# First raw-Bass version of the fused 39-field embedding gather, three-layer CIN and top MLP, with hand-placed semaphores on all five engines

A Trainium2 kernel in raw Bass, reviewed for correctness before it was run.

## The reference

~~~python
import numpy as np
import jax
import jax.numpy as jnp
def _softmax(x, axis=-1):
    return jax.nn.softmax(x, axis=axis)
def _gelu(x):
    return jax.nn.gelu(x, approximate=True)
def _silu(x):
    return jax.nn.silu(x)
def _sigmoid(x):
    return jax.nn.sigmoid(x)
def _layernorm(x, axis=-1, eps=1e-05):
    m = jnp.mean(x, axis=axis, keepdims=True)
    v = jnp.var(x, axis=axis, keepdims=True)
    return (x - m) / jnp.sqrt(v + eps)
def _scatter_add(tgt, idx, src, axis=0):
    return tgt.at[idx].add(src)
def _segment_sum(src, seg, n):
    return jax.ops.segment_sum(src, seg, n)
kernel_name = 'mk_dlrm_tower_d1_rec_r8_5ebdfb'
def setup_inputs(seed: int=0):
    np.random.seed(seed)
    _w = jnp.asarray
    def _rec_inputs():
        import jax
        import jax.numpy as jnp
        _tk = jax.random.key(seed)
        dense_ctx = jax.random.normal(jax.random.fold_in(_tk, 190), (2048, 16), jnp.float32)
        ids = jnp.stack([jax.random.randint(jax.random.fold_in(_tk, 200 + f), (2048,), 0, v, jnp.int32) for f, v in enumerate([125000, 125000, 125000, 125000, 1250, 125000, 1250, 1000, 1000, 12500, 125000, 12500, 1000, 1250, 1000, 125000, 1000, 1250, 12500, 1250, 1250, 125000, 12500, 1000, 125000, 125000, 12500, 1250, 1250, 1000, 125000, 1000, 1250, 125000, 1000, 1000, 1250, 125000, 1250])], axis=1)
        tbl_0 = 0.05 * jax.random.normal(jax.random.fold_in(_tk, 500 + 0), (125000, 16), jnp.float32)
        tbl_1 = 0.05 * jax.random.normal(jax.random.fold_in(_tk, 500 + 1), (125000, 16), jnp.float32)
        tbl_2 = 0.05 * jax.random.normal(jax.random.fold_in(_tk, 500 + 2), (125000, 16), jnp.float32)
        tbl_3 = 0.05 * jax.random.normal(jax.random.fold_in(_tk, 500 + 3), (125000, 16), jnp.float32)
        tbl_4 = 0.05 * jax.random.normal(jax.random.fold_in(_tk, 500 + 4), (1250, 16), jnp.float32)
        tbl_5 = 0.05 * jax.random.normal(jax.random.fold_in(_tk, 500 + 5), (125000, 16), jnp.float32)
        tbl_6 = 0.05 * jax.random.normal(jax.random.fold_in(_tk, 500 + 6), (1250, 16), jnp.float32)
        tbl_7 = 0.05 * jax.random.normal(jax.random.fold_in(_tk, 500 + 7), (1000, 16), jnp.float32)
        tbl_8 = 0.05 * jax.random.normal(jax.random.fold_in(_tk, 500 + 8), (1000, 16), jnp.float32)
        tbl_9 = 0.05 * jax.random.normal(jax.random.fold_in(_tk, 500 + 9), (12500, 16), jnp.float32)
        tbl_10 = 0.05 * jax.random.normal(jax.random.fold_in(_tk, 500 + 10), (125000, 16), jnp.float32)
        tbl_11 = 0.05 * jax.random.normal(jax.random.fold_in(_tk, 500 + 11), (12500, 16), jnp.float32)
        tbl_12 = 0.05 * jax.random.normal(jax.random.fold_in(_tk, 500 + 12), (1000, 16), jnp.float32)
        tbl_13 = 0.05 * jax.random.normal(jax.random.fold_in(_tk, 500 + 13), (1250, 16), jnp.float32)
        tbl_14 = 0.05 * jax.random.normal(jax.random.fold_in(_tk, 500 + 14), (1000, 16), jnp.float32)
        tbl_15 = 0.05 * jax.random.normal(jax.random.fold_in(_tk, 500 + 15), (125000, 16), jnp.float32)
        tbl_16 = 0.05 * jax.random.normal(jax.random.fold_in(_tk, 500 + 16), (1000, 16), jnp.float32)
        tbl_17 = 0.05 * jax.random.normal(jax.random.fold_in(_tk, 500 + 17), (1250, 16), jnp.float32)
        tbl_18 = 0.05 * jax.random.normal(jax.random.fold_in(_tk, 500 + 18), (12500, 16), jnp.float32)
        tbl_19 = 0.05 * jax.random.normal(jax.random.fold_in(_tk, 500 + 19), (1250, 16), jnp.float32)
        tbl_20 = 0.05 * jax.random.normal(jax.random.fold_in(_tk, 500 + 20), (1250, 16), jnp.float32)
        tbl_21 = 0.05 * jax.random.normal(jax.random.fold_in(_tk, 500 + 21), (125000, 16), jnp.float32)
        tbl_22 = 0.05 * jax.random.normal(jax.random.fold_in(_tk, 500 + 22), (12500, 16), jnp.float32)
        tbl_23 = 0.05 * jax.random.normal(jax.random.fold_in(_tk, 500 + 23), (1000, 16), jnp.float32)
        tbl_24 = 0.05 * jax.random.normal(jax.random.fold_in(_tk, 500 + 24), (125000, 16), jnp.float32)
        tbl_25 = 0.05 * jax.random.normal(jax.random.fold_in(_tk, 500 + 25), (125000, 16), jnp.float32)
        tbl_26 = 0.05 * jax.random.normal(jax.random.fold_in(_tk, 500 + 26), (12500, 16), jnp.float32)
        tbl_27 = 0.05 * jax.random.normal(jax.random.fold_in(_tk, 500 + 27), (1250, 16), jnp.float32)
        tbl_28 = 0.05 * jax.random.normal(jax.random.fold_in(_tk, 500 + 28), (1250, 16), jnp.float32)
        tbl_29 = 0.05 * jax.random.normal(jax.random.fold_in(_tk, 500 + 29), (1000, 16), jnp.float32)
        tbl_30 = 0.05 * jax.random.normal(jax.random.fold_in(_tk, 500 + 30), (125000, 16), jnp.float32)
        tbl_31 = 0.05 * jax.random.normal(jax.random.fold_in(_tk, 500 + 31), (1000, 16), jnp.float32)
        tbl_32 = 0.05 * jax.random.normal(jax.random.fold_in(_tk, 500 + 32), (1250, 16), jnp.float32)
        tbl_33 = 0.05 * jax.random.normal(jax.random.fold_in(_tk, 500 + 33), (125000, 16), jnp.float32)
        tbl_34 = 0.05 * jax.random.normal(jax.random.fold_in(_tk, 500 + 34), (1000, 16), jnp.float32)
        tbl_35 = 0.05 * jax.random.normal(jax.random.fold_in(_tk, 500 + 35), (1000, 16), jnp.float32)
        tbl_36 = 0.05 * jax.random.normal(jax.random.fold_in(_tk, 500 + 36), (1250, 16), jnp.float32)
        tbl_37 = 0.05 * jax.random.normal(jax.random.fold_in(_tk, 500 + 37), (125000, 16), jnp.float32)
        tbl_38 = 0.05 * jax.random.normal(jax.random.fold_in(_tk, 500 + 38), (1250, 16), jnp.float32)
        _rk = jax.random.fold_in(_tk, 7)
        W_top1 = 0.0606339 * jax.random.normal(jax.random.fold_in(_tk, 801), (272, 512), jnp.float32)
        W_top2 = 0.0441942 * jax.random.normal(jax.random.fold_in(_tk, 802), (512, 256), jnp.float32)
        W_top3 = 0.0625 * jax.random.normal(jax.random.fold_in(_tk, 803), (256, 1), jnp.float32)
        b_top1 = jnp.zeros((512,), jnp.float32)
        b_top2 = jnp.zeros((256,), jnp.float32)
        return (dense_ctx, ids, tbl_0, tbl_1, tbl_2, tbl_3, tbl_4, tbl_5, tbl_6, tbl_7, tbl_8, tbl_9, tbl_10, tbl_11, tbl_12, tbl_13, tbl_14, tbl_15, tbl_16, tbl_17, tbl_18, tbl_19, tbl_20, tbl_21, tbl_22, tbl_23, tbl_24, tbl_25, tbl_26, tbl_27, tbl_28, tbl_29, tbl_30, tbl_31, tbl_32, tbl_33, tbl_34, tbl_35, tbl_36, tbl_37, tbl_38, W_top1, b_top1, W_top2, b_top2, W_top3)
    dense_ctx, ids, tbl_0, tbl_1, tbl_2, tbl_3, tbl_4, tbl_5, tbl_6, tbl_7, tbl_8, tbl_9, tbl_10, tbl_11, tbl_12, tbl_13, tbl_14, tbl_15, tbl_16, tbl_17, tbl_18, tbl_19, tbl_20, tbl_21, tbl_22, tbl_23, tbl_24, tbl_25, tbl_26, tbl_27, tbl_28, tbl_29, tbl_30, tbl_31, tbl_32, tbl_33, tbl_34, tbl_35, tbl_36, tbl_37, tbl_38, W_top1, b_top1, W_top2, b_top2, W_top3 = _rec_inputs()
    def _L0_rec_setup():
        import jax, jax.numpy as jnp
        import numpy as np
        LAYER_SIZES = [128, 128, 128]
        F0 = 39
        D = 16
        B = 256
        key = jax.random.key(seed)
        ks = jax.random.split(key, 4)
        field_nums = [F0, LAYER_SIZES[0] // 2, LAYER_SIZES[1] // 2]
        x = jax.random.normal(ks[0], (B, F0, D), dtype=jnp.float32)
        W0 = jax.random.normal(ks[1], (F0 * field_nums[0], LAYER_SIZES[0]), dtype=jnp.float32) * 0.05
        W1 = jax.random.normal(ks[2], (F0 * field_nums[1], LAYER_SIZES[1]), dtype=jnp.float32) * 0.05
        W2 = jax.random.normal(ks[3], (F0 * field_nums[2], LAYER_SIZES[2]), dtype=jnp.float32) * 0.05
        b0 = jnp.zeros((LAYER_SIZES[0],), jnp.float32)
        b1 = jnp.zeros((LAYER_SIZES[1],), jnp.float32)
        b2 = jnp.zeros((LAYER_SIZES[2],), jnp.float32)
        return {'x': x, 'W0': W0, 'W1': W1, 'W2': W2, 'b0': b0, 'b1': b1, 'b2': b2}
    _L0_rec_all = _L0_rec_setup()
    _L0_rec_in = {k: v for k, v in _L0_rec_all.items() if k in ('W0', 'W1', 'W2', 'b0', 'b1', 'b2')}
    del _L0_rec_all
    return {'dense_ctx': dense_ctx, 'ids': ids, 'tbl_0': tbl_0, 'tbl_1': tbl_1, 'tbl_2': tbl_2, 'tbl_3': tbl_3, 'tbl_4': tbl_4, 'tbl_5': tbl_5, 'tbl_6': tbl_6, 'tbl_7': tbl_7, 'tbl_8': tbl_8, 'tbl_9': tbl_9, 'tbl_10': tbl_10, 'tbl_11': tbl_11, 'tbl_12': tbl_12, 'tbl_13': tbl_13, 'tbl_14': tbl_14, 'tbl_15': tbl_15, 'tbl_16': tbl_16, 'tbl_17': tbl_17, 'tbl_18': tbl_18, 'tbl_19': tbl_19, 'tbl_20': tbl_20, 'tbl_21': tbl_21, 'tbl_22': tbl_22, 'tbl_23': tbl_23, 'tbl_24': tbl_24, 'tbl_25': tbl_25, 'tbl_26': tbl_26, 'tbl_27': tbl_27, 'tbl_28': tbl_28, 'tbl_29': tbl_29, 'tbl_30': tbl_30, 'tbl_31': tbl_31, 'tbl_32': tbl_32, 'tbl_33': tbl_33, 'tbl_34': tbl_34, 'tbl_35': tbl_35, 'tbl_36': tbl_36, 'tbl_37': tbl_37, 'tbl_38': tbl_38, 'W_top1': W_top1, 'b_top1': b_top1, 'W_top2': W_top2, 'b_top2': b_top2, 'W_top3': W_top3, 'L0_rec_W0': _L0_rec_in['W0'], 'L0_rec_W1': _L0_rec_in['W1'], 'L0_rec_W2': _L0_rec_in['W2'], 'L0_rec_b0': _L0_rec_in['b0'], 'L0_rec_b1': _L0_rec_in['b1'], 'L0_rec_b2': _L0_rec_in['b2']}
def reference(dense_ctx, ids, tbl_0, tbl_1, tbl_2, tbl_3, tbl_4, tbl_5, tbl_6, tbl_7, tbl_8, tbl_9, tbl_10, tbl_11, tbl_12, tbl_13, tbl_14, tbl_15, tbl_16, tbl_17, tbl_18, tbl_19, tbl_20, tbl_21, tbl_22, tbl_23, tbl_24, tbl_25, tbl_26, tbl_27, tbl_28, tbl_29, tbl_30, tbl_31, tbl_32, tbl_33, tbl_34, tbl_35, tbl_36, tbl_37, tbl_38, W_top1, b_top1, W_top2, b_top2, W_top3, L0_rec_W0, L0_rec_W1, L0_rec_W2, L0_rec_b0, L0_rec_b1, L0_rec_b2):
    import jax
    import jax.numpy as jnp
    def _L0_rec_ref(x, W0, W1, W2, b0, b1, b2):
        import jax, jax.numpy as jnp
        import numpy as np
        LAYER_SIZES = [128, 128, 128]
        F0 = 39
        D = 16
        B = 256
        Ws = [W0, W1, W2]
        bs = [b0, b1, b2]
        h = x
        outs = []
        n_layers = len(LAYER_SIZES)
        for i, S in enumerate(LAYER_SIZES):
            Fk = h.shape[1]
            Wr = Ws[i].reshape(F0, Fk, S)
            out = jax.nn.relu(jnp.einsum('bfd,bgd,fgs->bsd', x, h, Wr) + bs[i][None, :, None])
            if i != n_layers - 1:
                h, direct = (out[:, :S // 2], out[:, S // 2:])
            else:
                direct = out
            outs.append(direct)
        result = jnp.concatenate(outs, axis=1)
        return jnp.sum(result, axis=-1)
    e = jnp.stack([tbl_0[ids[:, 0]], tbl_1[ids[:, 1]], tbl_2[ids[:, 2]], tbl_3[ids[:, 3]], tbl_4[ids[:, 4]], tbl_5[ids[:, 5]], tbl_6[ids[:, 6]], tbl_7[ids[:, 7]], tbl_8[ids[:, 8]], tbl_9[ids[:, 9]], tbl_10[ids[:, 10]], tbl_11[ids[:, 11]], tbl_12[ids[:, 12]], tbl_13[ids[:, 13]], tbl_14[ids[:, 14]], tbl_15[ids[:, 15]], tbl_16[ids[:, 16]], tbl_17[ids[:, 17]], tbl_18[ids[:, 18]], tbl_19[ids[:, 19]], tbl_20[ids[:, 20]], tbl_21[ids[:, 21]], tbl_22[ids[:, 22]], tbl_23[ids[:, 23]], tbl_24[ids[:, 24]], tbl_25[ids[:, 25]], tbl_26[ids[:, 26]], tbl_27[ids[:, 27]], tbl_28[ids[:, 28]], tbl_29[ids[:, 29]], tbl_30[ids[:, 30]], tbl_31[ids[:, 31]], tbl_32[ids[:, 32]], tbl_33[ids[:, 33]], tbl_34[ids[:, 34]], tbl_35[ids[:, 35]], tbl_36[ids[:, 36]], tbl_37[ids[:, 37]], tbl_38[ids[:, 38]]], axis=1)
    z = _L0_rec_ref(e, L0_rec_W0, L0_rec_W1, L0_rec_W2, L0_rec_b0, L0_rec_b1, L0_rec_b2)
    z = z.reshape(z.shape[0], -1)
    h = jnp.concatenate([z, dense_ctx], axis=1)
    h = jnp.maximum(h @ W_top1 + b_top1, 0.0)
    h = jnp.maximum(h @ W_top2 + b_top2, 0.0)
    y = h @ W_top3
    return y
_drawn_inputs = setup_inputs
def setup_inputs(seed=0):
    import zlib
    import numpy as np
    out = dict(_drawn_inputs(seed))
    spreads = {'b_top1': (0.0, 0.8),
     'b_top2': (0.0, 0.8),
     'L0_rec_b0': (0.0, 0.309),
     'L0_rec_b1': (0.0, 0.461),
     'L0_rec_b2': (0.0, 0.276)}
    factors = {'tbl_0': 8.0,
     'tbl_1': 8.0,
     'tbl_2': 8.0,
     'tbl_3': 8.0,
     'tbl_4': 8.0,
     'tbl_5': 8.0,
     'tbl_6': 8.0,
     'tbl_7': 8.0,
     'tbl_8': 8.0,
     'tbl_9': 8.0,
     'tbl_10': 8.0,
     'tbl_11': 8.0,
     'tbl_12': 8.0,
     'tbl_13': 8.0,
     'tbl_14': 8.0,
     'tbl_15': 8.0,
     'tbl_16': 8.0,
     'tbl_17': 8.0,
     'tbl_18': 8.0,
     'tbl_19': 8.0,
     'tbl_20': 8.0,
     'tbl_21': 8.0,
     'tbl_22': 7.229,
     'tbl_23': 8.0,
     'tbl_24': 8.0,
     'tbl_25': 8.0,
     'tbl_26': 8.0,
     'tbl_27': 8.0,
     'tbl_28': 8.0,
     'tbl_29': 8.0,
     'tbl_30': 8.0,
     'tbl_31': 7.126,
     'tbl_32': 8.0,
     'tbl_33': 8.0,
     'tbl_34': 8.0,
     'tbl_35': 8.0,
     'tbl_36': 8.0,
     'tbl_37': 8.0,
     'tbl_38': 8.0,
     'L0_rec_W0': 6.558,
     'L0_rec_W1': 3.266,
     'dense_ctx': 5.762}
    for name, (base, spread) in spreads.items():
        noise = np.random.default_rng([zlib.crc32(name.encode()), seed]).standard_normal(out[name].shape)
        drawn = base * np.exp(spread * noise) if base else spread * noise
        out[name] = jnp.asarray(drawn.astype(out[name].dtype))
    for name, factor in factors.items():
        out[name] = (out[name] * factor).astype(out[name].dtype)
    return out
~~~

## The kernel

A first version; none has passed the check yet.

The kernel runs the whole tower in one launch. Each 128-row tile is gathered, replicated and transposed into four blocks of four embedding dims, and the three CIN layers are built as Vector-engine products contracted on the Tensor engine. Layer 0 exploits symmetry, so it needs only 20 cyclic offsets and folded weights; layers 1 and 2 use field copies in SBUF multiplied by hidden activations kept in PSUM. An eight-slot product ring, a four-slot DRAM scratch and block-level software pipelining keep the engines overlapped, with peeled first and last blocks around a loop over tiles.

~~~python
from contextlib import ExitStack
import numpy as np
import concourse.bass as bass
from concourse import mybir
F32 = mybir.dt.float32
I32 = mybir.dt.int32
ALU = mybir.AluOpType
ACT = mybir.ActivationFunctionType
AX = mybir.AxisListType
P = 128
BATCH = 2048
FIELDS = 39
DIM = 16
TILES = BATCH // P
DB = 4
BPT = DIM // DB
BLOCKS = TILES * BPT
COLS = DB * P
LAYER = 128
HIDDEN = LAYER // 2
DELTAS = 3
OFFSETS = FIELDS // 2 + 1
K0 = -(-OFFSETS // DELTAS)
ROWS0 = FIELDS * DELTAS
FQ = 4
GB = 32
KF = -(-FIELDS // FQ)
NG = HIDDEN // GB
XROWS = FIELDS + K0 * DELTAS - 1
PAIR = 2
S0 = -(-K0 // PAIR)
SG = KF // PAIR
SL = NG * SG
STEP_SLOTS = S0 + 2 * SL
RING = 8
SCR = 4
DENSE = 16
H1, H2 = 512, 256
M1, M2 = H1 // P, H2 // P
assert STEP_SLOTS % RING == 0 and KF % PAIR == 0 and BPT == 4 and SCR == BPT
def first_slot(layer, m):
    peeled = isinstance(m, int)
    base0 = 2 * S0 + SL
    last = base0 + STEP_SLOTS * (BLOCKS - 2)
    if layer == 0:
        if peeled and m < 2:
            return m * S0
        return m * STEP_SLOTS + (base0 - 2 * STEP_SLOTS)
    if layer == 1:
        if peeled and m == 0:
            return 2 * S0
        if peeled and m == BLOCKS - 1:
            return last
        return m * STEP_SLOTS + (base0 - STEP_SLOTS + S0)
    if peeled and m == BLOCKS - 2:
        return last + SL
    if peeled and m == BLOCKS - 1:
        return last + 2 * SL
    return m * STEP_SLOTS + (base0 + S0 + SL)
def group_index(layer, m):
    peeled = isinstance(m, int)
    if layer == 0:
        return m if peeled and m < 2 else m * 3 - 3
    if layer == 1:
        if peeled and m == 0:
            return 2
        return 3 * m if peeled and m == BLOCKS - 1 else m * 3 + 1
    if peeled and m >= BLOCKS - 2:
        return 3 * (BLOCKS - 1) + 1 + (m - (BLOCKS - 2))
    return m * 3 + 5
def build(nc, ids, tables, dense_t, w0a, w0b, w1, w2, b_cin, wt1, bt1, wt2, bt2, wt3, y):
    with ExitStack() as ctx:
        def sb(name, shape, dt=F32):
            return ctx.enter_context(nc.sbuf_tensor(name, shape, dt))
        def ps(name, shape):
            return ctx.enter_context(nc.psum_tensor(name, shape, F32))
        def sem(name):
            return ctx.enter_context(nc.semaphore(name))
        x_scratch = nc.dram_tensor("x_scratch", (SCR, XROWS, COLS), F32)
        ids_all = sb("ids_all", [P, TILES * FIELDS], I32)
        ids_tile = sb("ids_tile", [P, FIELDS], I32)
        emb = sb("emb", [P, FIELDS * DIM])
        emb_rep = sb("emb_rep", [P, DIM, ROWS0])
        ident = sb("ident", [P, P])
        x_t = sb("x_t", [ROWS0, 2, COLS])
        x_shift = sb("x_shift", [ROWS0, 2, K0, COLS])
        x_copy = sb("x_copy", [P, SCR, KF, COLS])
        prod = sb("prod", [P, RING, PAIR, COLS])
        w0_sb = sb("w0_sb", [ROWS0, K0, LAYER])
        w1_sb = sb("w1_sb", [P, NG, KF, LAYER])
        w2_sb = sb("w2_sb", [P, NG, KF, LAYER])
        b_sb = sb("b_sb", [P, 3])
        direct01 = sb("direct01", [P, 2, COLS])
        direct2 = sb("direct2", [P, 2, COLS])
        part01 = sb("part01", [P, BPT, P])
        part2 = sb("part2", [P, BPT, P])
        z01 = sb("z01", [P, P])
        z2 = sb("z2", [P, P])
        dense_sb = sb("dense_sb", [DENSE, P])
        wt1_z = sb("wt1_z", [P, 2, H1])
        wt1_d = sb("wt1_d", [DENSE, H1])
        bt1_sb = sb("bt1_sb", [P, M1])
        wt2_sb = sb("wt2_sb", [P, M1, H2])
        bt2_sb = sb("bt2_sb", [P, M2])
        wt3_sb = sb("wt3_sb", [P, M2])
        h1 = sb("h1", [P, M1, P])
        h2 = sb("h2", [P, M2, P])
        y_sb = sb("y_sb", [1, P])
        x_rep = ps("x_rep", [ROWS0, COLS])
        hid = [ps(f"hid{layer}", [P, NG, COLS]) for layer in (1, 2)]
        acc = ps("acc", [P, 2, COLS])
        mlp = ps("mlp", [P, M1, P])
        ids_loaded = sem("ids_loaded")
        w_loaded = sem("w_loaded")
        mlp_w_loaded = sem("mlp_w_loaded")
        w0_summed = sem("w0_summed")
        ident_zeroed = sem("ident_zeroed")
        ident_ready = sem("ident_ready")
        ids_copied = sem("ids_copied")
        gathered = sem("gathered")
        emb_copied = sem("emb_copied")
        transposed = sem("transposed")
        x_t_ready = sem("x_t_ready")
        scratch_written = sem("scratch_written")
        shift_loaded = sem("shift_loaded")
        copy_loaded = sem("copy_loaded")
        prod_ready = sem("prod_ready")
        prod_used = sem("prod_used")
        group_done = sem("group_done")
        group_read = sem("group_read")
        hidden_ready = [sem(f"hidden_ready{layer}") for layer in (1, 2)]
        reduced = sem("reduced")
        parts01 = sem("parts01")
        parts2 = sem("parts2")
        z01_ready = sem("z01_ready")
        z2_ready = sem("z2_ready")
        dense_loaded = sem("dense_loaded")
        mlp1_done = sem("mlp1_done")
        mlp2_done = sem("mlp2_done")
        mlp3_done = sem("mlp3_done")
        h1_ready = sem("h1_ready")
        h2_ready = sem("h2_ready")
        y_ready = sem("y_ready")
        y_written = sem("y_written")
        block = ctx.enter_context(nc.Block())
        def steps(eng, body):
            for r in range(BPT):
                body(r, r)
            with eng.Fori(1, TILES - 1) as t:
                for j in range(BPT):
                    body(t * BPT + j, 2 * BPT + j)
            for r in range(BLOCKS - BPT, BLOCKS):
                body(r, r)
        @block.sync
        def _(sp):
            sp.dma_start(ids_all[:, :], ids).then_inc(ids_loaded, 16)
            sp.dma_start(w0_sb[:, :, :], w0a).then_inc(w_loaded, 16)
            sp.dma_start(prod[0:ROWS0, 0:2, :, :].rearrange("p a b c -> p (a b c)")[:, 0:K0 * LAYER],
                         w0b).then_inc(w_loaded, 16)
            sp.dma_start(b_sb[:, :], b_cin).then_inc(w_loaded, 16)
            sp.dma_start(w1_sb[:, :, :, :], w1).then_inc(w_loaded, 16)
            sp.dma_start(w2_sb[:, :, :, :], w2).then_inc(w_loaded, 16)
            sp.dma_start(wt1_z[:, :, :], wt1[0:2 * P, :].rearrange("(k p) n -> p k n", p=P)).then_inc(mlp_w_loaded, 16)
            sp.dma_start(wt1_d[:, :], wt1[2 * P:2 * P + DENSE, :]).then_inc(mlp_w_loaded, 16)
            sp.dma_start(wt2_sb[:, :, :], wt2.rearrange("(k p) n -> p k n", p=P)).then_inc(mlp_w_loaded, 16)
            sp.dma_start(bt1_sb[:, :], bt1).then_inc(mlp_w_loaded, 16)
            sp.dma_start(bt2_sb[:, :], bt2).then_inc(mlp_w_loaded, 16)
            sp.dma_start(wt3_sb[:, :], wt3).then_inc(mlp_w_loaded, 16)
            def spread_block(m, r):
                slot = r % SCR
                sp.wait_ge(x_t_ready, m + 1)
                if r >= SCR:
                    sp.wait_ge(shift_loaded, (m - SCR + 1) * (16 * K0))
                    sp.wait_ge(copy_loaded, (m - SCR + 1) * (16 * FQ))
                sp.dma_start(x_scratch.ap()[slot, 0:FIELDS, :],
                             x_t[0:ROWS0:DELTAS, r % 2, :]).then_inc(scratch_written, 16)
                sp.dma_start(x_scratch.ap()[slot, FIELDS:XROWS, :],
                             x_t[0:(XROWS - FIELDS) * DELTAS:DELTAS, r % 2, :]).then_inc(scratch_written, 16)
                sp.wait_ge(scratch_written, (m + 1) * 32)
                if r >= 2:
                    sp.wait_ge(prod_ready, first_slot(0, m - 2) + S0)
                for k in range(K0):
                    src = bass.AP(tensor=x_scratch, offset=(slot * XROWS + k * DELTAS) * COLS,
                                  ap=[[COLS, FIELDS], [COLS, DELTAS], [1, COLS]])
                    sp.dma_start(x_shift[:, r % 2, k, :], src).then_inc(shift_loaded, 16)
                if r >= SCR:
                    sp.wait_ge(prod_ready, first_slot(2, m - SCR) + SL)
                for q in range(FQ):
                    src = bass.AP(tensor=x_scratch, offset=(slot * XROWS + q) * COLS,
                                  ap=[[0, GB], [FQ * COLS, KF], [1, COLS]])
                    sp.dma_start(x_copy[q * GB:(q + 1) * GB, slot, :, :], src).then_inc(copy_loaded, 16)
            def load_dense(t):
                first = t * P if isinstance(t, int) else sp.snap(t * P)
                if not (isinstance(t, int) and t == 0):
                    sp.wait_ge(mlp1_done, t)
                sp.dma_start(dense_sb[:, :], dense_t[:, bass.ds(first, P)]).then_inc(dense_loaded, 16)
            spread_block(0, 0)
            spread_block(1, 1)
            def step(n, r):
                if r < BLOCKS - 2:
                    spread_block(n + 2, r + 2)
                if r % BPT == 0 and r > 0:
                    load_dense(n // BPT - 1 if isinstance(n, int) else tile_of[0] - 1)
            tile_of = [None]
            for r in range(BPT):
                step(r, r)
            with sp.Fori(1, TILES - 1) as t:
                tile_of[0] = t
                for j in range(BPT):
                    step(t * BPT + j, 2 * BPT + j)
            for r in range(BLOCKS - BPT, BLOCKS):
                step(r, r)
            load_dense(TILES - 1)
            sp.wait_ge(scratch_written, 32 * BLOCKS)
        @block.gpsimd
        def _(pool):
            nc.gpsimd.memset(ident[:, :], 0.0).then_inc(ident_zeroed, 1)
            pool.wait_ge(ids_loaded, 16)
            def gather_tile(t, first):
                if not first:
                    pool.wait_ge(gathered, t * (16 * FIELDS))
                    pool.wait_ge(emb_copied, t)
                    pool.wait_ge(ident_ready, 1)
                nc.gpsimd.tensor_copy(ids_tile[:, :], ids_all[:, bass.ds(t * FIELDS, FIELDS)]).then_inc(ids_copied, 1)
                pool.wait_ge(ids_copied, t + 1)
                pool.wait_ge(ids_loaded, 16)
                for f in range(FIELDS):
                    nc.gpsimd.indirect_dma_start(
                        out=emb[:, f * DIM:(f + 1) * DIM], out_offset=None, in_=tables[f],
                        in_offset=bass.IndirectOffsetOnAxis(ap=ids_tile[:, f:f + 1], axis=0),
                    ).then_inc(gathered, 16)
            gather_tile(0, True)
            pool.wait_ge(ident_zeroed, 1)
            nc.gpsimd.affine_select(out=ident[:, :], in_=ident[:, :], compare_op=ALU.not_equal, fill=1.0,
                                    base=0, pattern=[[-1, P]], channel_multiplier=1).then_inc(ident_ready, 1)
            with pool.Fori(1, TILES) as t:
                gather_tile(t, False)
        @block.scalar
        def _(act):
            def copy_emb(t):
                act.wait_ge(gathered, (t + 1) * (16 * FIELDS))
                if not (isinstance(t, int) and t == 0):
                    act.wait_ge(transposed, t * BPT)
                src = emb[:, :].rearrange("p (f d) -> p d f", d=DIM).unsqueeze(3).to_broadcast([P, DIM, FIELDS, DELTAS])
                dst = emb_rep[:, :, :].rearrange("p d (f j) -> p d f j", j=DELTAS)
                nc.scalar.activation(dst, src, ACT.Copy).then_inc(emb_copied, 1)
            def read_x(m, r):
                act.wait_ge(transposed, m + 1)
                if r >= 2:
                    act.wait_ge(scratch_written, (m - 1) * 32)
                nc.scalar.activation(x_t[:, r % 2, :], x_rep[:, :], ACT.Copy).then_inc(x_t_ready, 1)
            def read_group(layer, m, r):
                bank = acc[:, group_index(layer, r) % 2, :]
                act.wait_ge(group_done, group_index(layer, m) + 1)
                if layer < 2:
                    for g in range(NG):
                        if r >= 1:
                            act.wait_ge(prod_ready, first_slot(layer + 1, m - 1) + (g + 1) * SG)
                        for q in range(FQ):
                            last = nc.scalar.activation(
                                hid[layer][q * GB:(q + 1) * GB, g, :], bank[g * GB:(g + 1) * GB, :], ACT.Relu,
                                bias=b_sb[g * GB:(g + 1) * GB, layer:layer + 1])
                        last.then_inc(hidden_ready[layer], 1)
                    if layer == 0 and r >= 2:
                        act.wait_ge(reduced, m - 1)
                    nc.scalar.activation(direct01[layer * HIDDEN:(layer + 1) * HIDDEN, r % 2, :],
                                         bank[HIDDEN:LAYER, :], ACT.Relu,
                                         bias=b_sb[HIDDEN:LAYER, layer:layer + 1]).then_inc(group_read, 1)
                else:
                    if r >= 2:
                        act.wait_ge(parts2, m - 1)
                    nc.scalar.activation(direct2[:, r % 2, :], bank, ACT.Relu,
                                         bias=b_sb[:, layer:layer + 1]).then_inc(group_read, 1)
            def read_mlp1(t):
                act.wait_ge(mlp1_done, t + 1)
                for i in range(M1):
                    nc.scalar.activation(h1[:, i, :], mlp[:, i, :], ACT.Relu,
                                         bias=bt1_sb[:, i:i + 1]).then_inc(h1_ready, 1)
            def read_mlp2(t):
                act.wait_ge(mlp2_done, t + 1)
                for i in range(M2):
                    nc.scalar.activation(h2[:, i, :], mlp[:, i, :], ACT.Relu,
                                         bias=bt2_sb[:, i:i + 1]).then_inc(h2_ready, 1)
            def write_y(t):
                act.wait_ge(mlp3_done, t + 1)
                if not (isinstance(t, int) and t == 0):
                    act.wait_ge(y_written, t * 16)
                nc.scalar.activation(y_sb[:, :], mlp[0:1, M2, :], ACT.Copy).then_inc(y_ready, 1)
                act.wait_ge(y_ready, t + 1)
                act.dma_start(y[:, bass.ds(t * P, P)], y_sb[:, :]).then_inc(y_written, 16)
            copy_emb(0)
            read_x(0, 0)
            act.wait_ge(w_loaded, 16 * 5)
            read_group(0, 0, 0)
            read_x(1, 1)
            act.wait_ge(mlp_w_loaded, 16 * 6)
            def step(n, r, t):
                if r % BPT == 2 and r < BLOCKS - BPT:
                    copy_emb(t + 1)
                if r < BLOCKS - 1:
                    read_group(0, n + 1, r + 1)
                if r < BLOCKS - 2:
                    read_x(n + 2, r + 2)
                read_group(1, n, r)
                if r >= BPT and r % BPT == 2:
                    read_mlp1(t - 1)
                if r >= BPT and r % BPT == 3:
                    read_mlp2(t - 1)
                if r >= 1:
                    read_group(2, n - 1, r - 1)
                if r >= BPT and r % BPT == 3:
                    write_y(t - 1)
            for r in range(BPT):
                step(r, r, 0)
            with act.Fori(1, TILES - 1) as t:
                for j in range(BPT):
                    step(t * BPT + j, 2 * BPT + j, t)
            for r in range(BLOCKS - BPT, BLOCKS):
                step(r, r, TILES - 1)
            read_group(2, BLOCKS - 1, BLOCKS - 1)
            read_mlp1(TILES - 1)
            read_mlp2(TILES - 1)
            write_y(TILES - 1)
            act.wait_ge(y_written, 16 * TILES)
        @block.vector
        def _(dve):
            dve.wait_ge(w_loaded, 16 * 5)
            nc.vector.tensor_tensor(
                w0_sb[:, :, :], w0_sb[:, :, :],
                prod[0:ROWS0, 0:2, :, :].rearrange("p a b c -> p (a b c)")[:, 0:K0 * LAYER]
                .rearrange("p (k s) -> p k s", k=K0), ALU.add).then_inc(w0_summed, 1)
            dve.wait_ge(w0_summed, 1)
            def free_slot(layer, m, r, i):
                if first_slot(layer, r) + i >= RING:
                    dve.wait_ge(prod_used, first_slot(layer, m) + (i + 1 - RING))
                return (first_slot(layer, r) + i) % RING
            def products0(m, r):
                dve.wait_ge(shift_loaded, (m + 1) * (16 * K0))
                dve.wait_ge(transposed, m + 1)
                for i in range(S0):
                    k, n = i * PAIR, min(PAIR, K0 - i * PAIR)
                    slot = free_slot(0, m, r, i)
                    nc.vector.tensor_tensor(
                        prod[0:ROWS0, slot, 0:n, :],
                        x_rep[:, :].unsqueeze(1).to_broadcast([ROWS0, n, COLS]),
                        x_shift[:, r % 2, k:k + n, :], ALU.mult).then_inc(prod_ready, 1)
            def products(layer, m, r):
                dve.wait_ge(copy_loaded, (m + 1) * (16 * FQ))
                for g in range(NG):
                    dve.wait_ge(hidden_ready[layer - 1], m * NG + (g + 1))
                    for i in range(SG):
                        slot = free_slot(layer, m, r, g * SG + i)
                        nc.vector.tensor_tensor(
                            prod[:, slot, :, :],
                            hid[layer - 1][:, g, :].unsqueeze(1).to_broadcast([P, PAIR, COLS]),
                            x_copy[:, r % SCR, i * PAIR:(i + 1) * PAIR, :], ALU.mult).then_inc(prod_ready, 1)
            def sum_block(direct, half, part, slot):
                return nc.vector.tensor_reduce(
                    part[:, slot, :], direct[:, half, :].rearrange("p (d b) -> p b d", d=DB), AX.X, ALU.add)
            def sum_tile(part, z):
                return nc.vector.tensor_reduce(z[:, :], part[:, :, :].rearrange("p j b -> p b j"), AX.X, ALU.add)
            def sum01(m, r, t):
                dve.wait_ge(group_read, group_index(1, m) + 1)
                if r >= BPT and r % BPT == 0:
                    dve.wait_ge(z01_ready, t)
                sum_block(direct01, r % 2, part01, r % BPT).then_inc(reduced, 1)
                if r % BPT == BPT - 1:
                    dve.wait_ge(reduced, m + 1)
                    if r >= BPT:
                        dve.wait_ge(mlp1_done, t)
                    sum_tile(part01, z01).then_inc(z01_ready, 1)
            def sum2(m, r, t):
                dve.wait_ge(group_read, group_index(2, m) + 1)
                if r >= BPT and r % BPT == 0:
                    dve.wait_ge(z2_ready, t)
                sum_block(direct2, r % 2, part2, r % BPT).then_inc(parts2, 1)
                if r % BPT == BPT - 1:
                    dve.wait_ge(parts2, m + 1)
                    if r >= BPT:
                        dve.wait_ge(mlp1_done, t)
                    sum_tile(part2, z2).then_inc(z2_ready, 1)
            products0(0, 0)
            def step(n, r, t):
                if r < BLOCKS - 1:
                    products0(n + 1, r + 1)
                products(1, n, r)
                if r >= 1:
                    sum01(n - 1, r - 1, t if r % BPT >= 1 else t - 1)
                if r >= 2:
                    sum2(n - 2, r - 2, t if r % BPT >= 2 else t - 1)
                if r >= 1:
                    products(2, n - 1, r - 1)
            for r in range(BPT):
                step(r, r, 0)
            with dve.Fori(1, TILES - 1) as t:
                for j in range(BPT):
                    step(t * BPT + j, 2 * BPT + j, t)
            for r in range(BLOCKS - BPT, BLOCKS):
                step(r, r, TILES - 1)
            products(2, BLOCKS - 1, BLOCKS - 1)
            sum01(BLOCKS - 1, BLOCKS - 1, TILES - 1)
            sum2(BLOCKS - 2, BLOCKS - 2, TILES - 1)
            sum2(BLOCKS - 1, BLOCKS - 1, TILES - 1)
        @block.tensor
        def _(pe):
            def transpose_block(m, r, t):
                pe.wait_ge(emb_copied, t + 1)
                if r >= 1:
                    pe.wait_ge(prod_ready, first_slot(0, m - 1) + S0)
                    pe.wait_ge(x_t_ready, m)
                for d in range(DB):
                    last = nc.tensor.transpose(x_rep[:, d * P:(d + 1) * P], emb_rep[:, (r % BPT) * DB + d, :],
                                               ident[:, :])
                last.then_inc(transposed, 1)
            def contract(layer, m, r):
                bank = acc[:, group_index(layer, r) % 2, :]
                if group_index(layer, r) >= 2:
                    pe.wait_ge(group_read, group_index(layer, m) - 1)
                slots = S0 if layer == 0 else SL
                for i in range(slots):
                    slot = (first_slot(layer, r) + i) % RING
                    pe.wait_ge(prod_ready, first_slot(layer, m) + (i + 1))
                    n = min(PAIR, K0 - i * PAIR) if layer == 0 else PAIR
                    for e in range(n):
                        if layer == 0:
                            w, rhs = w0_sb[:, i * PAIR + e, :], prod[0:ROWS0, slot, e, :]
                        else:
                            w = (w1_sb, w2_sb)[layer - 1][:, i // SG, (i % SG) * PAIR + e, :]
                            rhs = prod[:, slot, e, :]
                        last = nc.tensor.matmul(bank, w, rhs, start=(i == 0 and e == 0),
                                                stop=(i == slots - 1 and e == n - 1))
                    last.then_inc(prod_used, 1)
                pe.wait_ge(prod_used, first_slot(layer, m) + slots)
                pe.sem_inc(group_done, 1)
            def mlp1(t, first):
                pe.wait_ge(z01_ready, t + 1)
                pe.wait_ge(z2_ready, t + 1)
                pe.wait_ge(dense_loaded, (t + 1) * 16)
                if not first:
                    pe.wait_ge(y_ready, t)
                for i in range(M1):
                    cols = slice(i * P, (i + 1) * P)
                    nc.tensor.matmul(mlp[:, i, :], wt1_z[:, 0, cols], z01[:, :], start=True, stop=False)
                    nc.tensor.matmul(mlp[:, i, :], wt1_z[:, 1, cols], z2[:, :], start=False, stop=False)
                    last = nc.tensor.matmul(mlp[:, i, :], wt1_d[:, cols], dense_sb[:, :], start=False, stop=True)
                last.then_inc(mlp1_done, 1)
            def mlp2(t):
                pe.wait_ge(h1_ready, (t + 1) * M1)
                for i in range(M2):
                    for k in range(M1):
                        last = nc.tensor.matmul(mlp[:, i, :], wt2_sb[:, k, i * P:(i + 1) * P], h1[:, k, :],
                                                start=(k == 0), stop=(k == M1 - 1))
                last.then_inc(mlp2_done, 1)
            def mlp3(t):
                pe.wait_ge(h2_ready, (t + 1) * M2)
                for k in range(M2):
                    last = nc.tensor.matmul(mlp[0:1, M2, :], wt3_sb[:, k:k + 1], h2[:, k, :],
                                            start=(k == 0), stop=(k == M2 - 1))
                last.then_inc(mlp3_done, 1)
            pe.wait_ge(ident_ready, 1)
            transpose_block(0, 0, 0)
            pe.wait_ge(w0_summed, 1)
            contract(0, 0, 0)
            transpose_block(1, 1, 0)
            pe.wait_ge(mlp_w_loaded, 16 * 6)
            def step(n, r, t):
                if r < BLOCKS - 1:
                    contract(0, n + 1, r + 1)
                if r < BLOCKS - 2:
                    transpose_block(n + 2, r + 2, t if r % BPT < 2 else t + 1)
                contract(1, n, r)
                if r >= BPT and r % BPT == 2:
                    mlp1(t - 1, r == BPT + 2)
                if r >= BPT and r % BPT == 3:
                    mlp2(t - 1)
                if r >= 1:
                    contract(2, n - 1, r - 1)
                if r >= BPT and r % BPT == 3:
                    mlp3(t - 1)
            for r in range(BPT):
                step(r, r, 0)
            with pe.Fori(1, TILES - 1) as t:
                for j in range(BPT):
                    step(t * BPT + j, 2 * BPT + j, t)
            for r in range(BLOCKS - BPT, BLOCKS):
                step(r, r, TILES - 1)
            contract(2, BLOCKS - 1, BLOCKS - 1)
            mlp1(TILES - 1, False)
            mlp2(TILES - 1)
            mlp3(TILES - 1)
def kernel(**inputs):
    import concourse.bacc as bacc
    from concourse.bass_utils import run_bass_kernel_spmd
    nc = bacc.Bacc("TRN2", target_bir_lowering=False, num_devices=1)
    arrays = {}
    def given(name, a):
        a = np.ascontiguousarray(a)
        arrays[name] = a
        return nc.dram_tensor(name, a.shape, mybir.dt.from_np(a.dtype), kind="ExternalInput").ap()
    def arr(name):
        return np.asarray(inputs[name])
    ids = given("ids_in", arr("ids").reshape(TILES, P, FIELDS).transpose(1, 0, 2).reshape(P, TILES * FIELDS))
    tables = [given(f"tbl_{f}_in", arr(f"tbl_{f}")) for f in range(FIELDS)]
    dense_t = given("dense_t_in", arr("dense_ctx").T)
    w = arr("L0_rec_W0").reshape(FIELDS, FIELDS, LAYER)
    pairs = [np.zeros((FIELDS, DELTAS, K0, LAYER), w.dtype) for _ in range(2)]
    fields = np.arange(FIELDS)
    for k in range(K0):
        for j in range(DELTAS):
            delta = k * DELTAS + j
            if delta < OFFSETS:
                pairs[0][:, j, k] = w[fields, (fields + delta) % FIELDS]
                if delta > 0:
                    pairs[1][:, j, k] = w[(fields + delta) % FIELDS, fields]
    w0a = given("w0a_in", pairs[0].reshape(ROWS0, K0, LAYER))
    w0b = given("w0b_in", pairs[1].reshape(ROWS0, K0 * LAYER))
    def by_tile(w):
        full = np.zeros((KF * FQ, HIDDEN, LAYER), w.dtype)
        full[:FIELDS] = w.reshape(FIELDS, HIDDEN, LAYER)
        return full.reshape(KF, FQ, NG, GB, LAYER).transpose(1, 3, 2, 0, 4).reshape(P, NG, KF, LAYER)
    w1 = given("w1_in", by_tile(arr("L0_rec_W1")))
    w2 = given("w2_in", by_tile(arr("L0_rec_W2")))
    b_cin = given("b_cin_in", np.stack([arr(f"L0_rec_b{i}") for i in range(3)], axis=1))
    wt1 = given("wt1_in", arr("W_top1"))
    bt1 = given("bt1_in", arr("b_top1").reshape(M1, P).T)
    wt2 = given("wt2_in", arr("W_top2"))
    bt2 = given("bt2_in", arr("b_top2").reshape(M2, P).T)
    wt3 = given("wt3_in", arr("W_top3").reshape(M2, P).T)
    y = nc.dram_tensor("y_out", (1, BATCH), F32, kind="ExternalOutput").ap()
    build(nc, ids, tables, dense_t, w0a, w0b, w1, w2, b_cin, wt1, bt1, wt2, bt2, wt3, y)
    result = run_bass_kernel_spmd(nc, [arrays], core_ids=[0])
    return result.results[0]["y_out"].reshape(BATCH, 1)
~~~

## The check

The check is the build for the chip, then a run in the instruction-level simulator with its race detector on. The run must end, and the outputs must be finite and agree with the reference within bounds. The ways it can end:

A. it passes
B. a data race: two accesses to the same memory (SBUF, PSUM or DRAM) that nothing orders, a PSUM bank conflict among them
C. a semaphore race: a wait that different increments can meet, or an increment or clear that is not ordered with a wait and can change what the wait sees
D. deadlock or hang: instructions wait on each other for ever, whether the build finds the cycle, the simulator stops, or the run times out
E. NaN or inf turns up in an output or on the way
F. wrong values: finite, but they differ from the reference by more than the check allows
G. a read of memory that was never written or still holds another tile's data, or an access out of bounds
H. the build refuses the kernel: no space, an operand or instruction that the hardware rules do not allow, or a check of the builder such as low-precision accumulation
I. the chip stops the program with an error

## The review, before the run

**Space.** With 32-byte rounding the SBUF tensors total about 212,448 bytes per partition. The Trainium skill's SBUF page leaves 224 − 16 = 208 KiB, which is 212,992 bytes. It fits with roughly 500 bytes to spare. PSUM is `x_rep` 1 + `hid` 4 + `acc` 2 + `mlp` 1 = 8 banks, exactly full.

**Slot and group arithmetic.**
- Product slots run 0, 4, 8, then 18, 22, 32 in step 1, and 42 in step 2. `first_slot` gives these values, and 1506, 1516, 1526 at the tail.
- `group_index` gives 0, 1, 2, then 3n, 3n+1, 3n+2, and ends 189, 190, 191.
- Loop bodies use `r = 8 + j` for Python indices. The offset from `m` is 4(t−2) blocks, or 96(t−2) slots and 12(t−2) groups, so ring slot and bank parity agree.

**Deadlock.** PE, ACT and DVE take groups in the same order. A ten-slot layer exceeds the ring, but its `contract` needs only groups two back to have been read, so PE can drain it. `read_group(0, n+1)` waits for `products(1, n)`, which PE drains without that read. The `mlp1`/`mlp2`/`mlp3` positions match the ACT reads. No cycle found.

**PSUM.**
- `x_rep`: the DVE read follows the ACT read through `x_t_ready`, the scratch write and `shift_loaded`. PE rewrites it after both `prod_ready` and `x_t_ready`.
- `hid` is rewritten per bank, after that bank's products.
- `acc` is guarded by `group_read`.
- `mlp` groups sharing one bank run one after another, so each `start` clears only finished groups.

**Layout and numerics.**
- The last shifted row is 18 + 40 = 58, inside the 59 scratch rows.
- Offset 20 and padded field 39 have zero weight and finite data.
- `by_tile`, the 64/64/128 concatenation and the dense rows match the reference.
- Bias and partition starts fall on 0, 32, 64 or 96.
- The [39, 3, 512] source into a [117, 512] destination has equal element counts. It is a small build risk.

**DMA semaphores.**
- `gathered`, `scratch_written`, `dense_loaded` and `y_written` each drain before the next batch is issued.
- `shift_loaded` is also safe. Shift loads of m+1 need `x_t_ready` m+2, hence the transpose of m+1, hence `products0(m)`, which waited for all shift loads of m.

**Least trusted: `copy_loaded`.** Each block issues four DMAs with `.then_inc(copy_loaded, 16)` on one shared semaphore. The consumer is `dve.wait_ge(copy_loaded, (m + 1) * (16 * FQ))` in `products`.

Nothing makes the copies of block m land before those of m+1 are issued. `spread_block(m+1)` needs `x_t_ready`, `scratch_written` and old `prod_ready` values. That chain passes through `products0(m)`, which waits for shift loads but not copies. DVE reaches `products(1, 0)` only after `products0(1)`, whose shift loads are issued immediately before the copies of block 1.

At the wait for 64, eight DMAs may therefore be outstanding. Three copies of block 0 (48) plus one of block 1 (16) satisfy it while part of `x_copy` slot 0 is still unwritten.

SP's own `sp.wait_ge(copy_loaded, (m - SCR + 1) * (16 * FQ))` is no remedy. It looks four blocks back and is a partial-count wait of the same kind. The four slots of `x_copy` separate the data but not the counts.

Sharing the SP queue does not help either. The skill's DMA page says completion is not FIFO per issuing engine and asks for one semaphore per in-flight slot.

Timing hides this: copies take roughly 10 µs and a steady step about 30 µs. The values would probably be right, but a detector that works from ordering should object. The main way to pass is a detector that treats one queue's completions as ordered.

**Other orderings checked.** `direct01` is guarded by `reduced`, `direct2` by `parts2`, `z01`/`z2` by `mlp1_done`, `y_sb` by `y_written`, `emb_rep` by `transposed`, `ids_tile` by `gathered`, and `prod` by `prod_used`. All hold with the right counts.

Chances: A 28%, B 9%, C 46%, D 3%, E 1%, F 2%, G 2%, H 8%, I 1%.

Forecast: C

## The result

The version failed with a semaphore race.

~~~text
SemaphoreRace: DVE (I-1196) waits for semaphore $113 copy_loaded >= 64, which can be met by SP (I-75) (incremented it to 16), SP (I-76) (incremented it to 32), SP (I-77) (incremented it to 48), SP (I-78) (incremented it to 64) and also by SP (I-90) (incremented it to 80), SP (I-91) (incremented it to 96), SP (I-92) (incremented it to 112), SP (I-93) (incremented it to 128): on hardware the wait may pass after either.
~~~

## The repair

A later version passed the same check. Against the failing version:

~~~diff
--- before.py
+++ after.py
@@ -68,6 +68,10 @@
     if peeled and m >= BLOCKS - 2:
         return 3 * (BLOCKS - 1) + 1 + (m - (BLOCKS - 2))
     return m * 3 + 5
+def shift_count(m, r):
+    return (m - r % 2) * (8 * K0) + 16 * K0
+def copy_count(m, r):
+    return (m - r % SCR) * (16 * FQ // SCR) + 16 * FQ
 def build(nc, ids, tables, dense_t, w0a, w0b, w1, w2, b_cin, wt1, bt1, wt2, bt2, wt3, y):
     with ExitStack() as ctx:
         def sb(name, shape, dt=F32):
@@ -117,13 +121,14 @@
         ident_zeroed = sem("ident_zeroed")
         ident_ready = sem("ident_ready")
         ids_copied = sem("ids_copied")
+        gathers_begun = sem("gathers_begun")
         gathered = sem("gathered")
         emb_copied = sem("emb_copied")
         transposed = sem("transposed")
         x_t_ready = sem("x_t_ready")
         scratch_written = sem("scratch_written")
-        shift_loaded = sem("shift_loaded")
-        copy_loaded = sem("copy_loaded")
+        shift_loaded = [sem(f"shift_loaded{i}") for i in range(2)]
+        copy_loaded = [sem(f"copy_loaded{i}") for i in range(SCR)]
         prod_ready = sem("prod_ready")
         prod_used = sem("prod_used")
         group_done = sem("group_done")
@@ -170,25 +175,25 @@
                 slot = r % SCR
                 sp.wait_ge(x_t_ready, m + 1)
                 if r >= SCR:
-                    sp.wait_ge(shift_loaded, (m - SCR + 1) * (16 * K0))
-                    sp.wait_ge(copy_loaded, (m - SCR + 1) * (16 * FQ))
+                    sp.wait_ge(shift_loaded[r % 2], shift_count(m - SCR, r))
+                    sp.wait_ge(copy_loaded[slot], copy_count(m - SCR, r))
                 sp.dma_start(x_scratch.ap()[slot, 0:FIELDS, :],
                              x_t[0:ROWS0:DELTAS, r % 2, :]).then_inc(scratch_written, 16)
                 sp.dma_start(x_scratch.ap()[slot, FIELDS:XROWS, :],
                              x_t[0:(XROWS - FIELDS) * DELTAS:DELTAS, r % 2, :]).then_inc(scratch_written, 16)
-                sp.wait_ge(scratch_written, (m + 1) * 32)
+                sp.wait_ge(scratch_written, m * 32 + 32)
                 if r >= 2:
                     sp.wait_ge(prod_ready, first_slot(0, m - 2) + S0)
                 for k in range(K0):
                     src = bass.AP(tensor=x_scratch, offset=(slot * XROWS + k * DELTAS) * COLS,
                                   ap=[[COLS, FIELDS], [COLS, DELTAS], [1, COLS]])
-                    sp.dma_start(x_shift[:, r % 2, k, :], src).then_inc(shift_loaded, 16)
+                    sp.dma_start(x_shift[:, r % 2, k, :], src).then_inc(shift_loaded[r % 2], 16)
                 if r >= SCR:
                     sp.wait_ge(prod_ready, first_slot(2, m - SCR) + SL)
                 for q in range(FQ):
                     src = bass.AP(tensor=x_scratch, offset=(slot * XROWS + q) * COLS,
                                   ap=[[0, GB], [FQ * COLS, KF], [1, COLS]])
-                    sp.dma_start(x_copy[q * GB:(q + 1) * GB, slot, :, :], src).then_inc(copy_loaded, 16)
+                    sp.dma_start(x_copy[q * GB:(q + 1) * GB, slot, :, :], src).then_inc(copy_loaded[slot], 16)
             def load_dense(t):
                 first = t * P if isinstance(t, int) else sp.snap(t * P)
                 if not (isinstance(t, int) and t == 0):
@@ -220,10 +225,9 @@
                 if not first:
                     pool.wait_ge(gathered, t * (16 * FIELDS))
                     pool.wait_ge(emb_copied, t)
-                    pool.wait_ge(ident_ready, 1)
                 nc.gpsimd.tensor_copy(ids_tile[:, :], ids_all[:, bass.ds(t * FIELDS, FIELDS)]).then_inc(ids_copied, 1)
                 pool.wait_ge(ids_copied, t + 1)
-                pool.wait_ge(ids_loaded, 16)
+                pool.sem_inc(gathers_begun, 1)
                 for f in range(FIELDS):
                     nc.gpsimd.indirect_dma_start(
                         out=emb[:, f * DIM:(f + 1) * DIM], out_offset=None, in_=tables[f],
@@ -335,7 +339,7 @@
                     dve.wait_ge(prod_used, first_slot(layer, m) + (i + 1 - RING))
                 return (first_slot(layer, r) + i) % RING
             def products0(m, r):
-                dve.wait_ge(shift_loaded, (m + 1) * (16 * K0))
+                dve.wait_ge(shift_loaded[r % 2], shift_count(m, r))
                 dve.wait_ge(transposed, m + 1)
                 for i in range(S0):
                     k, n = i * PAIR, min(PAIR, K0 - i * PAIR)
@@ -345,7 +349,7 @@
                         x_rep[:, :].unsqueeze(1).to_broadcast([ROWS0, n, COLS]),
                         x_shift[:, r % 2, k:k + n, :], ALU.mult).then_inc(prod_ready, 1)
             def products(layer, m, r):
-                dve.wait_ge(copy_loaded, (m + 1) * (16 * FQ))
+                dve.wait_ge(copy_loaded[r % SCR], copy_count(m, r))
                 for g in range(NG):
                     dve.wait_ge(hidden_ready[layer - 1], m * NG + (g + 1))
                     for i in range(SG):
~~~

## Which parts matter

Each of these was run through the same check:

- only the part of the repair at lines 71 to 71 (from `def build(nc, ids, tables, dense_t, w0a, w0b, w1, w2, b_cin, wt1, bt1,`) of the failing version: failed with a semaphore race, as before

## Why

**The fault.** `copy_loaded` is a single semaphore for all four slots of `x_copy`. `spread_block` issues `FQ` = 4 DMAs per block, each with `.then_inc(copy_loaded, 16)`, so one block adds 64. `products` waits with `dve.wait_ge(copy_loaded, (m + 1) * (16 * FQ))`, which for block 0 is 64. That threshold counts increments from any block.

**Order of events.**
1. SP runs `spread_block(0, 0)` and then `spread_block(1, 1)`.
2. Block 1 first waits for `x_t_ready` 2. That needs ACT's `read_x(1, 1)`, hence `transpose_block(1, 1, 0)`.
3. That transpose waits for `x_t_ready` 1 and `prod_ready` 4 (`first_slot(0, 0) + S0`, with `S0` = 4). The four products come from `products0(0, 0)`, which waited for shift loads, not copies.
4. Block 1's own `scratch_written` wait counts only scratch writes. The `r >= 2` and `r >= SCR` waits are skipped at r = 1.
5. SP can therefore issue block 1's four copies while block 0's are in flight. DVE's first wait for 64 is in `products(1, 0, 0)`, after `products0(1, 1)`.

The tool lists these two sets: I-75 to I-78 raise the count to 64, and I-90 to I-93 raise it to 128. Between them lie eleven instructions. That agrees with two waits, two scratch writes and seven shift loads (`K0` = 7) of block 1.

Three copies of block 0 and one of block 1 also give 48 + 16 = 64. The wait can then pass while some partitions of `x_copy` slot 0 are not known to be filled. Block 2 cannot add to this particular wait: `read_x(2, 2)` follows `read_group(0, 1, 1)`, which waits for the products of `products(1, 0, 0)`.

**What removes it.** The repair makes `copy_loaded` a list of `SCR` semaphores, increments `copy_loaded[slot]`, and waits on `copy_loaded[r % SCR]` for `copy_count(m, r)`. With `16 * FQ // SCR` = 16, the count is 64 for blocks 0 to 3, 128 for blocks 4 to 7, and so on.

The next copies into a slot come four blocks later. Before them SP waits for `copy_loaded[slot]` itself and for `prod_ready` at `first_slot(2, m - SCR) + SL`. By then both DVE waits on the older block have passed. At each wait the slot's earlier copies have all landed and only one block's four copies can be outstanding on that semaphore, so this is a cure and not a silencing.

**What the other lines do.** The one part run, the definitions of `shift_count` and `copy_count` alone, failed as before. That is expected, since nothing calls them there. It does not separate the remaining changes.

- `m * 32 + 32` equals `(m + 1) * 32`, so it is not a different wait.
- The dropped `ident_ready` and `ids_loaded` waits and the added `gathers_begun` do not touch `copy_loaded`. No printed line waits on `gathers_begun`.
- The `shift_loaded` split is not what cures this message. In the old code, shift loads of block m + 1 need `transpose_block` of m + 1, hence `products0` of m, which has already waited for every shift load of block m.

**Not settled.** The tool reports one race. Whether another would have followed, so that the shift or Pool changes are also needed, is not shown. The smallest repair the evidence suggests is the `copy_loaded` split with `copy_count` alone; it is not run.

## On a chip

It could do harm on a chip: `products` could multiply by `x_copy` partitions that are unwritten or still hold the block of four earlier. This rests on the code and on the Trainium skill's page "DMA: Bandwidth & Descriptors", which reports stale reads on trn2 when two DMAs in flight share a semaphore. Whether the timing of this kernel would ever bring it about is not shown.

## The review in hindsight

The review was right, in both letter and cause. The deciding step was "Nothing makes the copies of block m land before those of m+1 are issued." It followed the chain behind `spread_block(m+1)` and saw that it passes through shift loads and never through the copies of block m. The sum "Three copies of block 0 (48) plus one of block 1 (16) satisfy it" is one mixture of the two sets that the tool lists for the wait at 64, though the tool prints no mixture itself, and the count of eight outstanding DMAs matches the eight it lists.

It applied the same test to `shift_loaded` and found a wait in the chain there, which separates the two semaphores properly.

One sentence is weaker than the rest. "Timing hides this: copies take roughly 10 µs and a steady step about 30 µs" gives figures without working. It also argues from the steady step, while the first wait for 64 stands in the peeled step 0, right after `products0(1, 1)`. The verdict does not depend on it.

## What to carry to other kernels

When several DMAs count on one semaphore and the buffer has several slots, ask for each wait whether the next batch can be issued before this batch has landed. Trace the issuer's waits back and look for one that covers the earlier batch's completion. If there is none, a total such as 64 can be made from a mixture of batches, even on one issuing queue. Give each slot its own semaphore, and check that a reissue into that slot is ordered after the consumer's wait has passed and after its reads of the slot are done.
